# A change to a kernel

A Trainium2 kernel in Tile. Each change is traced through the code before it is run; then its result is given, and at the end why.

## The inputs

From the reference program:

~~~python
kernel_name = 'mk_perceiver_d4_seqx_r4_a4ad10'
~~~

The reference program's inputs, by name, type and shape:

~~~text
x: float32 [2, 256, 256]
ctx_1024: float32 [2, 4096, 256]
L0_xattn_edge_index: int32 [2, 16]
L0_xattn_Wq: float32 [256, 256]
L0_xattn_bq: float32 [256]
L0_xattn_Wk: float32 [256, 256]
L0_xattn_bk: float32 [256]
L0_xattn_Wv: float32 [256, 256]
L0_xattn_bv: float32 [256]
L0_attn_Wq: float32 [256, 256]
L0_attn_bq: float32 [256]
L0_attn_Wk: float32 [256, 256]
L0_attn_bk: float32 [256]
L0_attn_Wv: float32 [256, 256]
L0_attn_bv: float32 [256]
L0_attn_Wo: float32 [256, 256]
L0_attn_bo: float32 [256]
L0_ffn_w_gate: float32 [1024, 256]
L0_ffn_w_up: float32 [1024, 256]
L0_ffn_w_down: float32 [256, 1024]
L1_xattn_Wq: float32 [16, 256, 64]
L1_xattn_bq: float32 [16, 64]
L1_xattn_Wk: float32 [16, 256, 64]
L1_xattn_bk: float32 [16, 64]
L1_xattn_Wv: float32 [16, 256, 64]
L1_xattn_bv: float32 [16, 64]
L1_xattn_Wo: float32 [1024, 256]
L1_xattn_bo: float32 [256]
L1_attn_W_in: float32 [256, 1344]
L1_attn_conv_w: float32 [128, 1, 4]
L1_attn_conv_b: float32 [128]
L1_attn_W_dt: float32 [64, 512]
L1_attn_dt_bias: float32 [512]
L1_attn_A_log: float32 [512, 16]
L1_attn_D: float32 [512]
L1_attn_W_out: float32 [512, 256]
L1_ffn_weight_int8: int8 [256, 256]
L1_ffn_weight_scale: float32 [256, 1]
L1_ffn_bias: float32 [256]
L2_xattn_pe: float32 [512, 64]
L2_xattn_W_in: float32 [256, 256]
L2_xattn_b_in: float32 [256]
L2_xattn_g_ln: float32 [256]
L2_xattn_beta_ln: float32 [256]
L2_xattn_Wp1: float32 [64, 320]
L2_xattn_bp1: float32 [320]
L2_xattn_Wp2: float32 [320, 256]
L2_xattn_bp2: float32 [256]
L2_xattn_a: float32 [1]
L2_xattn_g1: float32 [256]
L2_xattn_be1: float32 [256]
L2_xattn_W1a: float32 [256, 512]
L2_xattn_b1a: float32 [512]
L2_xattn_W1b: float32 [512, 256]
L2_xattn_b1b: float32 [256]
L2_xattn_g2: float32 [256]
L2_xattn_be2: float32 [256]
L2_xattn_W2a: float32 [256, 512]
L2_xattn_b2a: float32 [512]
L2_xattn_W2b: float32 [512, 256]
L2_xattn_b2b: float32 [256]
L2_attn_Wq: float32 [256, 256]
L2_attn_Wk: float32 [256, 256]
L2_attn_Wv: float32 [256, 256]
L2_ffn_norm1_w: float32 [256]
L2_ffn_norm2_w: float32 [256]
L2_ffn_wq: float32 [256, 256]
L2_ffn_wk: float32 [256, 256]
L2_ffn_wv: float32 [256, 256]
L2_ffn_wo: float32 [256, 256]
L2_ffn_router_w: float32 [256, 8]
L2_ffn_sh_gate: float32 [256, 512]
L2_ffn_sh_up: float32 [256, 512]
L2_ffn_sh_down: float32 [512, 256]
L2_ffn_e_gate: float32 [8, 256, 512]
L2_ffn_e_up: float32 [8, 256, 512]
L2_ffn_e_down: float32 [8, 512, 256]
L3_xattn_w_q: float32 [256, 256]
L3_xattn_w_kv: float32 [256, 32]
L3_xattn_w_concat: float32 [256, 256]
L3_attn_gamma: float32 [256]
L3_attn_beta: float32 [256]
L3_attn_Wq: float32 [256, 256]
L3_attn_Wk: float32 [256, 256]
L3_attn_Wv: float32 [256, 256]
L3_attn_Wr: float32 [256, 256]
L3_attn_u_bias: float32 [16, 16]
L3_attn_v_bias: float32 [16, 16]
L3_attn_Wo: float32 [256, 256]
L3_attn_bo: float32 [256]
L3_attn_rel_pos_emb: float32 [2501, 256]
L3_ffn_gate_w: float32 [8, 256]
L3_ffn_gate_b: float32 [8]
L3_ffn_w1: float32 [8, 1024, 256]
L3_ffn_b1: float32 [8, 1024]
L3_ffn_w2: float32 [8, 256, 1024]
L3_ffn_b2: float32 [8, 256]
~~~

## The kernel

This version passes the check below. Parts that the changes do not touch are left out, as marked.

~~~python
from contextlib import ExitStack
from functools import partial
import numpy as np
import concourse.bass as bass
import concourse.tile as tile
from concourse import bass_isa, mybir
from concourse.bass import ds, ts
from concourse.masks import make_identity
F32 = mybir.dt.float32
BF16 = mybir.dt.bfloat16
I8 = mybir.dt.int8
U32 = mybir.dt.uint32
AF = mybir.ActivationFunctionType
ALU = mybir.AluOpType
AX = mybir.AxisListType
PSUM = bass.MemoryType.PSUM
DRAM = bass.MemoryType.DRAM
P = 128
B = 2
L = 256
D = 256
NT = B * L // P
NK = 4096
H = 16
KC = D // P
HK = NK // 2
# ... lines 27 to 46 left out
    both = np.stack([np.cos(ang), np.sin(ang)], 1).astype(np.float32)
# ... lines 48 to 85 left out
def _layout(a):
    f = {}
    ctx = a["ctx_1024"].reshape(B * NK, D)
# ... lines 89 to 144 left out
    cols = {
# ... lines 146 to 172 left out
    rows = {
# ... lines 174 to 182 left out
        at, n = {}, 0
# ... lines 184 to 190 left out
class Perceiver:
    def __init__(self, ctx, tc, dram, col_at, row_at):
        nc = self.nc = tc.nc
        self.tc, self.dram, self.col_at, self.row_at = tc, dram, col_at, row_at
        self.n_evac = 0
        pool = lambda **k: ctx.enter_context(tc.tile_pool(**k))
        self.const = pool(name="const", bufs=1)
        self.xp = pool(name="xp", bufs=2)
        self.wp = pool(name="wp", bufs=4)
        self.sm = pool(name="sm", bufs=4)
        self.ps = pool(name="ps", bufs=3, space=PSUM)
        self.psa = pool(name="psa", bufs=2, space=PSUM)
        self.ident = self.const.tile([P, P], F32, name="ident")
        make_identity(nc, self.ident)
        self.cols = self.const.tile(list(dram["cols"].shape), F32, name="cols")
        nc.sync.dma_start(self.cols, dram["cols"])
    def col(self, name, i=0):
        at, n = self.col_at[name]
        assert i < n
        return self.cols[:, at + i : at + i + 1]
    def colv(self, name):
        at, n = self.col_at[name]
        return self.cols[:, at : at + n]
    def row(self, pool, name):
        at, n = self.row_at[name]
# ... lines 216 to 223 left out
    def bank(self, shape, tag="mm"):
        return self.ps.tile(shape, F32, name=f"ps_{tag}", tag=tag)
    def acc(self, shape):
        return self.psa.tile(shape, F32, name="acc", tag="acc")
    def evac(self, out, in_):
        self.n_evac += 1
        if self.n_evac % 2:
            self.nc.scalar.copy(out, in_)
        else:
            self.nc.vector.tensor_copy(out, in_)
    def mm(self, out, pairs):
        for i, (lhsT, rhs) in enumerate(pairs):
            self.nc.tensor.matmul(out, lhsT, rhs, start=i == 0, stop=i == len(pairs) - 1)
    @staticmethod
    def in_turn(units):
        waiting = None
        for front, back in units:
            got = front()
            if waiting is not None:
                waiting[0](waiting[1])
            waiting = back, got
        waiting[0](waiting[1])
# ... lines 246 to 292 left out
    def linear(self, xT, w, add, out=None):
# ... lines 294 to 299 left out
    def plus_row(self, pool, x, row):
        y = pool.tile([P, NT, D], F32, name="xb", tag="xb")
        for t in range(NT):
            self.nc.gpsimd.tensor_add(y[:, t, :], x[:, t, :], row)
        return y
    def ctx_chunks(self, pool, b):
        out = []
        for c in range(4):
            t = pool.tile([P, KC, 1024], F32, name="ctxT", tag="ctxT")
            self.nc.sync.dma_start(t, self.dram["ctxT"][:, b * 4 + c])
            out.append(t)
        return out
    def ctx_softmax(self, pool, score, scale, shift=None):
        nc = self.nc
        mx = self.sm.tile([P, 8], F32, name="mx", tag="mx")
        halves = []
        for h in range(2):
            s = pool.tile([P, HK], F32, name="S", tag="S")
            for i in range(4):
                j = 4 * h + i
                ps = self.bank([P, 512])
                self.mm(ps, score(j))
                first, op = (scale, ALU.mult) if shift is None else (shift, ALU.add)
                nc.vector.tensor_scalar(
                    s[:, ts(i, 512)], ps, first, None, op, ALU.max, accum_out=mx[:, j : j + 1]
                )
            halves.append(s)
        nm = self.sm.tile([P, 1], F32, name="nm", tag="nm")
        nc.vector.tensor_reduce(nm, mx, AX.X, ALU.max, negate=True)
        k = 1.0
        if shift is not None:
            nc.vector.tensor_scalar_mul(nm, nm, scale)
            k = scale
        sums = self.sm.tile([P, 2], F32, name="sums", tag="sums")
        for h in range(2):
            nc.scalar.activation(halves[h], halves[h], AF.Exp, bias=nm, scale=k, accum_out=sums[:, h : h + 1])
        rec = self.sm.tile([P, 1], F32, name="rec", tag="rec")
        nc.vector.tensor_add(rec, sums[:, 0:1], sums[:, 1:2])
        nc.vector.reciprocal(rec, rec)
        return halves, rec
    def weigh(self, pool, halves, steps):
        nc = self.nc
        prev = None
        for g in range(8):
            ps = self.bank([P, 512], "tr")
            for i in range(4):
                k = 4 * g + i
                nc.tensor.transpose(ps[:, ts(i, P)], halves[k // 16][:, ts(k % 16, P)], self.ident)
            pt = pool.tile([P, 512], F32, name="PT", tag="PT")
            self.evac(pt, ps)
            if prev is not None:
                for i in range(4):
                    steps(4 * (g - 1) + i, prev[:, ts(i, P)])
            prev = pt
        for i in range(4):
            steps(28 + i, prev[:, ts(i, P)])
    def l0_xattn(self, x, cpool):
        nc = self.nc
        with ExitStack() as s:
            pool = s.enter_context(self.tc.tile_pool(name="l0x", bufs=1))
            pt_pool = s.enter_context(self.tc.tile_pool(name="l0x_pt", bufs=4))
            sp = s.enter_context(self.tc.tile_pool(name="l0x_s", bufs=4))
            np_ = s.enter_context(self.tc.tile_pool(name="l0x_c", bufs=4))
            wq, wk = self.weight("l0x_wq"), self.weight("l0x_wk")
            bv = self.row(pool, "l0x_bv")
            xnT = self.to_T(self.layernorm(x))
            qT = pool.tile([P, KC, NT * P], F32, name="qT")
# ... lines 367 to 381 left out
            units = []
            def unit(t, ctx):
                def front():
                    if t % 2 == 0:
                        ctx["T"] = self.ctx_chunks(cpool, t // 2)
                    return self.ctx_softmax(
                        sp,
                        lambda j: [
                            (qkT[:, k, ts(t, P)], ctx["T"][j // 2][:, k, ts(j % 2, 512)]) for k in range(KC)
                        ],
                        1.0 / 16.0,
                        shift=qb[:, t : t + 1],
                    )
                def back(got):
                    halves, rec = got
                    if t % 2 == 0:
                        ctx["rows"] = []
                        for c in range(4):
                            ct = np_.tile([P, 8, D], F32, name="ctx", tag="ctx")
                            nc.sync.dma_start(ct, self.dram["ctx"][:, ds(t // 2 * 32 + c * 8, 8)])
                            ctx["rows"].append(ct)
                    av = self.acc([P, D])
                    self.weigh(
                        pt_pool,
                        halves,
                        lambda k, blk: nc.tensor.matmul(
                            av, blk, ctx["rows"][k // 8][:, k % 8, :], start=k == 0, stop=k == 31
                        ),
                    )
                    nc.vector.tensor_scalar_mul(u[:, t, :], av, rec)
                return front, back
            for b in range(B):
                ctx = {}
                units += [unit(2 * b, ctx), unit(2 * b + 1, ctx)]
            self.in_turn(units)
            wv = self.weight("l0x_wv")
            uT = self.to_T(u, pool, "uT")
            return self.linear(uT, wv, self.plus_row(pool, x, bv))
    def proj_heads(self, pool, name, w, xT, biases=(None,)):
        outs = [pool.tile([P, 4, NT * P], F32, name=f"{name}{i}") for i in range(len(biases))]
        for c in range(4):
            ps = self.bank([P, NT * P])
            self.mm(ps, [(w[:, k, ts(c, P)], xT[:, k, :]) for k in range(KC)])
            for o, bias in zip(outs, biases):
                if bias is None:
                    self.evac(o[:, c, :], ps)
                else:
                    self.nc.vector.tensor_scalar_add(o[:, c, :], ps, self.col(bias, c))
        return outs
    def proj_tokens(self, pool, w, xT, bias=None):
        n = w.shape[2]
        y = pool.tile([P, NT, n], F32, name=f"tok{n}")
        for t in range(NT):
            ps = self.bank([P, n])
            self.mm(ps, [(xT[:, k, ts(t, P)], w[:, k, :]) for k in range(KC)])
            if bias is None:
                self.evac(y[:, t, :], ps)
            else:
                self.nc.vector.tensor_add(y[:, t, :], ps, bias)
        return y
    def rope_heads(self, pool, qk, interleaved):
        nc = self.nc
        tab = pool.tile([P, 2, 2, 8], F32, name="rope")
        nc.sync.dma_start(tab, self.dram["rope"])
        qT = pool.tile([P, 4, NT * P], F32, name="qT")
        kT = pool.tile([P, 4, NT * P], F32, name="kT")
        with self.tc.tile_pool(name="rope", bufs=4) as rp, self.tc.tile_pool(name="rope2", bufs=2) as rp2:
            padded = []
            for t in range(NT):
                v = qk[:, t, :].rearrange("p (h d) -> p h d", d=16)
                pad = rp.tile([P, 2 * H, 32], F32, name="pad")
# ... lines 453 to 460 left out
                shape = [P, 2 * H, 8]
                cos = tab[:, t % 2, 0, :].unsqueeze(1).to_broadcast(shape)
                sin = tab[:, t % 2, 1, :].unsqueeze(1).to_broadcast(shape)
                tmp = [rp2.tile(shape, F32, name=f"rt{i}", tag=f"rt{i}") for i in range(4)]
# ... lines 465 to 470 left out
                padded.append(pad.rearrange("p (s h) d -> p s (h d)", s=2))
            for s, dst in enumerate((qT, kT)):
                for c in range(4):
                    ps = self.bank([P, NT * P], "tr")
                    for t in range(NT):
                        nc.tensor.transpose(ps[:, ts(t, P)], padded[t][:, s, ts(c, P)], self.ident)
                    self.evac(dst[:, c, :], ps)
        return qT, kT
    def self_attention(self, pool, qT, kT, v, scale, extra=None):
        nc = self.nc
        z = pool.tile([P, NT, D], F32, name="z")
        with self.tc.tile_pool(name="sa_p", bufs=4) as sp, self.tc.tile_pool(name="sa_pt", bufs=4) as pp:
            def front(t):
                b = t // 2
                more = extra(t) if extra is not None else None
                nm = self.sm.tile([P, H], F32, name="nmh", tag="nmh")
                sums = self.sm.tile([P, H], F32, name="sumh", tag="sumh")
                halves = []
                for j in range(2):
                    pr = sp.tile([P, HK], F32, name="Pr", tag="Pr")
                    prh = pr.rearrange("p (h k) -> p h k", k=L)
                    for r in range(4):
                        ps = self.bank([P, 2, L])
                        rows = slice(32 * r, 32 * r + 16)
                        for i in range(2):
                            c = 2 * j + i
                            nc.tensor.matmul(
                                ps[:, i, :],
                                qT[rows, c, ts(t, P)],
                                kT[rows, c, ts(b, L)],
                                start=True,
                                stop=True,
                            )
                        src = ps
                        if more is not None:
                            src = prh[:, ds(r, 2, step=4), :]
                            nc.vector.tensor_add(src, ps, more[:, ds(8 * j + r, 2, step=4), :])
                        neg = nm[:, ds(8 * j + r, 2, step=4)]
                        nc.vector.tensor_reduce(neg, src, AX.X, ALU.max, negate=True)
                        nc.vector.tensor_scalar_mul(neg, neg, scale)
                        for i in range(2):
                            h = 8 * j + 4 * i + r
                            nc.scalar.activation(
                                prh[:, 4 * i + r, :],
                                src[:, i, :],
                                AF.Exp,
                                bias=nm[:, h : h + 1],
                                scale=scale,
                                accum_out=sums[:, h : h + 1],
                            )
                    halves.append(pr)
                rec = self.sm.tile([P, H], F32, name="rech", tag="rech")
                nc.vector.reciprocal(rec, sums)
                return halves, rec
            def back(t, got):
                halves, rec = got
                av = self.acc([P, D])
                def step(k, blk):
                    h, kt = divmod(k, 2)
                    nc.tensor.matmul(
                        av[:, ts(h, 16)], blk, v[:, t // 2 * 2 + kt, ts(h, 16)], start=kt == 0, stop=kt == 1
                    )
                self.weigh(pp, halves, step)
                nc.vector.tensor_mul(
                    z[:, t, :].rearrange("p (h d) -> p h d", d=16),
                    av.rearrange("p (h d) -> p h d", d=16),
                    rec.unsqueeze(2).to_broadcast([P, H, 16]),
                )
            self.in_turn([(partial(front, t), partial(back, t)) for t in range(NT)])
        return z
    def l0_attn(self, x):
        with self.tc.tile_pool(name="l0a", bufs=1) as pool:
            wqk, wv, wo = self.weight("l0a_wqk"), self.weight("l0a_wv"), self.weight("l0a_wo")
            bias = self.row(pool, "l0a_b")
            xnT = self.to_T(self.layernorm(x))
            qk = self.proj_tokens(pool, wqk, xnT, bias[:, 0:512])
            v = self.proj_tokens(pool, wv, xnT, bias[:, 512:768])
            qT, kT = self.rope_heads(pool, qk, interleaved=False)
            z = self.self_attention(pool, qT, kT, v, 0.25)
            zT = self.to_T(z, pool, "zT")
            return self.linear(zT, wo, self.plus_row(pool, x, bias[:, 768:1024]))
    def ternary(self, pool, name):
        nc = self.nc
        w = self.weight(name)
        n = w.shape[1] * w.shape[2]
        flat = w.rearrange("p k n -> p (k n)")
        part = self.sm.tile([P, 1], F32, name="part", tag="part")
        nc.vector.tensor_reduce(part, flat, AX.X, ALU.add, apply_absolute_value=True)
        total = self.sm.tile([P, 1], F32, name="total", tag="total")
        nc.gpsimd.partition_all_reduce(total, part, P, bass_isa.ReduceOp.add)
        mean = pool.tile([P, 1], F32, name=f"mean_{name}")
        nc.vector.tensor_scalar(mean, total, 1.0 / (P * n), 1e-5, ALU.mult, ALU.max)
        inv = self.sm.tile([P, 1], F32, name="winv", tag="winv")
        nc.vector.reciprocal(inv, mean)
        nc.vector.tensor_scalar(flat, flat, inv, ROUND, ALU.mult, ALU.add)
        nc.vector.tensor_scalar(flat, flat, ROUND, -1.0, ALU.subtract, ALU.max)
        q = pool.tile(list(w.shape), BF16, name=f"q_{name}")
        nc.vector.tensor_scalar_min(q.rearrange("p k n -> p (k n)"), flat, 1.0)
        return q, mean
    def act_quant(self, x):
        nc = self.nc
        step = self.sm.tile([P, NT], F32, name="step", tag="step")
        nc.vector.tensor_reduce(step, x, AX.X, ALU.max, apply_absolute_value=True)
        nc.vector.tensor_scalar_max(step, step, 1e-5)
        inv = self.sm.tile([P, NT], F32, name="sinv", tag="sinv")
        nc.vector.reciprocal(inv, step)
        nc.vector.tensor_scalar_mul(inv, inv, 127.0)
        nc.vector.tensor_scalar_mul(step, step, 1.0 / 127.0)
        for t in range(NT):
            nc.vector.tensor_scalar(x[:, t, :], x[:, t, :], inv[:, t : t + 1], ROUND, ALU.mult, ALU.add)
            nc.vector.tensor_scalar(x[:, t, :], x[:, t, :], ROUND, -128.0, ALU.subtract, ALU.max)
            nc.vector.tensor_scalar_min(x[:, t, :], x[:, t, :], 127.0)
        return step
    def l0_ffn(self, x):
        nc = self.nc
        with self.tc.tile_pool(name="l0f", bufs=1) as pool, self.tc.tile_pool(name="l0f2", bufs=3) as p2:
            wg, mg = self.ternary(pool, "l0f_wg")
            wu, mu = self.ternary(pool, "l0f_wu")
            wd, md = self.ternary(pool, "l0f_wd")
            xn = self.layernorm(x)
            sx = self.act_quant(xn)
            xT = self.to_T(xn, pool, "xqT", dtype=BF16)
            sg = self.sm.tile([P, NT], F32, name="sg", tag="sg")
            nc.vector.tensor_scalar_mul(sg, sx, mg)
            su = self.sm.tile([P, NT], F32, name="su", tag="su")
            nc.vector.tensor_scalar_mul(su, sx, mu)
            h = pool.tile([P, NT, 1024], F32, name="h")
            for t in range(NT):
                for j in range(2):
                    pg, pu = self.bank([P, 512]), self.bank([P, 512])
                    self.mm(pg, [(xT[:, k, ts(t, P)], wg[:, k, ts(j, 512)]) for k in range(KC)])
                    self.mm(pu, [(xT[:, k, ts(t, P)], wu[:, k, ts(j, 512)]) for k in range(KC)])
                    g = p2.tile([P, 512], F32, name="gate")
                    nc.scalar.activation(g, pg, AF.Silu, scale=sg[:, t : t + 1])
                    nc.vector.scalar_tensor_tensor(
                        h[:, t, ts(j, 512)], pu, su[:, t : t + 1], g, ALU.mult, ALU.mult
                    )
            sh = self.act_quant(h)
            hT = self.to_T(h, pool, "hqT", dtype=BF16)
            sd = self.sm.tile([P, NT], F32, name="sd", tag="sd")
            nc.vector.tensor_scalar_mul(sd, sh, md)
            y = self.xp.tile([P, NT, D], F32, name="xres", tag="xres")
            for t in range(NT):
                ps = self.bank([P, D])
                self.mm(ps, [(hT[:, k, ts(t, P)], wd[:, k, :]) for k in range(8)])
                nc.vector.scalar_tensor_tensor(y[:, t, :], ps, sd[:, t : t + 1], x[:, t, :], ALU.mult, ALU.add)
            return y
    def l1_xattn(self, x, cpool):
        nc = self.nc
# ... lines 620 to 717 stand in the diff
        nc.vector.scalar_tensor_tensor(e, v, -1.0, v, ALU.mult, ALU.max)
        nc.scalar.activation(e, e, AF.Exp, scale=-1.0)
        nc.vector.tensor_scalar_add(q, e, 2.0)
        nc.vector.reciprocal(q, q)
        nc.vector.tensor_mul(e, e, q)
        nc.vector.tensor_mul(q, e, e)
        nc.vector.tensor_scalar_mul(p, q, 1.0 / 15.0)
        for k in range(6, 0, -1):
            nc.vector.scalar_tensor_tensor(p, p, 1.0 / (2 * k + 1), q, ALU.add, ALU.mult)
        nc.vector.scalar_tensor_tensor(p, p, 1.0, e, ALU.add, ALU.mult)
        nc.vector.tensor_scalar_max(v, v, 0.0)
        nc.vector.scalar_tensor_tensor(out, p, 2.0, v, ALU.mult, ALU.add)
    def l1_attn(self, x):
        nc = self.nc
        T = NT * P
        with ExitStack() as s:
            pool = s.enter_context(self.tc.tile_pool(name="l1a", bufs=1))
            p3 = s.enter_context(self.tc.tile_pool(name="l1a3", bufs=3))
            win = pool.tile([P, KC, 1344], F32, name="win")
            nc.sync.dma_start(win, self.dram["l1a_win"])
            wdt = self.weight("l1a_wdt")
            wout = self.weight("l1a_wout")
            mats = {}
            for n in "egfx":
                src = self.dram[f"spread_{n}"]
                mats[n] = pool.tile(list(src.shape), F32, name=f"mat_{n}")
                nc.sync.dma_start(mats[n], src)
            xnT = self.to_T(self.layernorm(x))
            def project(at, n):
                ps = self.bank([n, T])
                self.mm(ps, [(win[:, k, at : at + n], xnT[:, k, :]) for k in range(KC)])
                return ps
            zs = pool.tile([P, 4, T], F32, name="zs")
            for j in range(4):
                nc.scalar.activation(zs[:, j, :], project(j * P, P), AF.Silu)
            xpad = pool.tile([P, B, L + 3], F32, name="xpad")
            nc.gpsimd.memset(xpad[:, :, 0:3], 0.0)
            nc.vector.tensor_copy(xpad[:, :, 3:], project(512, P).rearrange("p (b l) -> p b l", b=B))
            xc = pool.tile([P, B, L], F32, name="xc")
            nc.vector.tensor_scalar_mul(xc, xpad[:, :, 0:L], self.col("conv_w", 0))
            for k in range(1, 4):
                nc.vector.scalar_tensor_tensor(
                    xc, xpad[:, :, k : k + L], self.col("conv_w", k), xc, ALU.mult, ALU.add
                )
            nc.scalar.activation(xc, xc, AF.Silu, bias=self.col("conv_b"))
            bT = pool.tile([P, T], F32, name="bT")
            self.evac(bT, project(640, P))
            cT = pool.tile([P, 4, T], F32, name="cT")
            for j in range(4):
                self.evac(cT[:, j, :], project(768 + j * P, P))
            dtT = pool.tile([64, T], F32, name="dtT")
            self.evac(dtT, project(1280, 64))
            dt2 = self.sm.tile([P, 4], F32, name="dt2", tag="dt2")
            nc.vector.tensor_scalar_mul(dt2, self.colv("dt_bias"), 2.0)
            neg_a = pool.tile([P, 64], F32, name="neg_a")
            nc.scalar.activation(neg_a, self.colv("a_log"), AF.Exp)
# ... lines 774 to 776 left out
            for j in range(4):
# ... lines 778 to 782 left out
                self.evac(xr[:, j, :], ps)
# ... lines 784 to 787 left out
            for g in range(8):
                ps = self.bank([P, T])
                self.mm(ps, [(mats["f"][:, ts(g, P)], bT)])
                self.evac(bg[:, g, :], ps)
            yz = pool.tile([P, 4, T], F32, name="yz")
            for j in range(4):
                ys = self.acc([P, T])
                for i in range(16):
                    pd, px = self.bank([P, T]), self.bank([P, T], "tr")
# ... lines 797 to 800 left out
                    nc.scalar.activation(a, pd, AF.Exp, scale=neg_a[:, n : n + 1])
# ... lines 802 to 804 left out
                    for b in range(B):
                        nc.vector.tensor_tensor_scan(
                            h[:, ts(b, L)], a[:, ts(b, L)], bb[:, ts(b, L)], 0.0, ALU.mult, ALU.add
# ... lines 808 to 812 left out
                nc.vector.scalar_tensor_tensor(
                    yz[:, j, :], xr[:, j, :], self.col("ssm_d", j), ys, ALU.mult, ALU.add
# ... lines 815 to 817 left out
    def l1_ffn(self, x):
        nc = self.nc
        with self.tc.tile_pool(name="l1f", bufs=1) as pool:
            w8 = pool.tile([P, KC, D], I8, name="w8")
            nc.sync.dma_start(w8, self.dram["l1f_w"].bitcast(I8))
            w = pool.tile([P, KC, D], BF16, name="w")
            nc.vector.tensor_copy(w, w8)
            rows = self.row(pool, "l1f")
            xn = self.layernorm(x)
            part = self.sm.tile([P, 1], F32, name="part", tag="part")
            nc.vector.tensor_reduce(part, xn, AX.XY, ALU.max, apply_absolute_value=True)
            step = self.sm.tile([P, 1], F32, name="total", tag="total")
            nc.gpsimd.partition_all_reduce(step, part, P, bass_isa.ReduceOp.max)
            nc.vector.tensor_scalar(step, step, 1.0 / 127.0, 1e-5, ALU.mult, ALU.max)
            inv = self.sm.tile([P, 1], F32, name="winv", tag="winv")
            nc.vector.reciprocal(inv, step)
            nc.vector.tensor_scalar(xn, xn, inv, ROUND, ALU.mult, ALU.add)
# ... lines 835 to 837 left out
            xb = self.plus_row(pool, x, rows[:, D : 2 * D])
            y = self.xp.tile([P, NT, D], F32, name="xres", tag="xres")
            for t in range(NT):
                ps = self.bank([P, D])
                self.mm(ps, [(xT[:, k, ts(t, P)], w[:, k, :]) for k in range(KC)])
                nc.vector.scalar_tensor_tensor(y[:, t, :], ps, step, rows[:, 0:D], ALU.mult, ALU.mult)
                nc.vector.tensor_add(y[:, t, :], y[:, t, :], xb[:, t, :])
            return y
    def ffn2(self, pool, x, gain, shift, wa, ba, wb, row):
# ... lines 847 to 850 left out
        for c in range(4):
            ps = self.bank([P, NT * P])
            self.mm(ps, [(wa[:, k, ts(c, P)], yT[:, k, :]) for k in range(KC)])
            nc.scalar.activation(hT[:, c, :], ps, AF.Silu, bias=self.col(ba, c))
        out = pool.tile([P, NT, D], F32, name="ffn_out", tag="ffn_out")
        return self.linear(hT, wb, self.plus_row(pool, x, row), out=out)
    def l2_xattn(self, x):
        nc = self.nc
        with ExitStack() as s:
            pool = s.enter_context(self.tc.tile_pool(name="l2x", bufs=1))
            p2 = s.enter_context(self.tc.tile_pool(name="l2x2", bufs=2))
            cc = []
            for b in range(B):
                t = pool.tile([P, KC, 1024], F32, name=f"c{b}")
                nc.sync.dma_start(t, self.dram["ctxT"][:, 4 * b])
                cc.append(t)
            win = self.weight("l2x_win")
            rows = self.row(pool, "l2x")
            row = lambda i: rows[:, ts(i, D)]
            def const(name, src):
                t = pool.tile(list(src.shape), F32, name=name)
                nc.sync.dma_start(t, src)
                return t
            peT = const("peT", self.dram["l2x_pe"])
            wp1 = const("wp1", self.dram["l2x_wp1"])
            wp2 = const("wp2", self.dram["l2x_wp2"])
            fh = const("fh", self.dram["fh"])
            fz = const("fz", self.dram["fz"])
            finv = const("finv", self.dram["finv"])
            h1 = pool.tile([P, 3, 512], F32, name="h1")
            for c, n in enumerate((P, P, 64)):
                ps = self.bank([n, 512])
                self.mm(ps, [(wp1[:, c * P : c * P + n], peT)])
                nc.scalar.activation(h1[:n, c, :], ps, AF.Silu, bias=self.col("bp1", c)[:n])
            rate = self.sm.tile([P, 1], F32, name="rate", tag="rate")
            nc.scalar.activation(rate, self.col("decay"), AF.Exp)
            nc.vector.tensor_scalar_mul(rate, rate, -1.0)
            win_t = self.sm.tile([P, 4], F32, name="win_t", tag="win_t")
            nc.scalar.activation(win_t, self.colv("taps"), AF.Exp, scale=rate)
            filt = pool.tile([P, 2, 2, D], F32, name="filt")
            for u in range(2):
                for ph in range(2):
                    ps = self.bank([P, D])
                    cols = ds(2 * P * u + ph, P, step=2)
                    self.mm(ps, [(h1[:n, c, cols], wp2[:n, c, :]) for c, n in enumerate((P, P, 64))])
# ... lines 896 to 899 left out
            for c in range(5):
# ... lines 901 to 903 left out
                self.evac(fs[:, c], ps)
            zn = pool.tile([P, 16, D], F32, name="zn")
            for u in range(4):
                for b in range(B):
                    ps = self.bank([P, 2, D])
                    for ph in range(2):
                        cols = ds(2 * P * u + ph, P, step=2)
                        self.mm(ps[:, ph, :], [(cc[b][:, k, cols], win[:, k, :]) for k in range(KC)])
                    nc.vector.tensor_add(
                        zn[:, ts(2 * u + b, 2), :], ps, row(0).unsqueeze(1).to_broadcast([P, 2, D])
                    )
            self.layernorm(zn)
            for i in range(16):
                nc.gpsimd.tensor_mul(zn[:, i, :], zn[:, i, :], row(1))
                nc.gpsimd.tensor_add(zn[:, i, :], zn[:, i, :], row(2))
            conv = pool.tile([P, NT, D], F32, name="conv")
            for b in range(B):
                prods = []
                for c in range(2):
                    sp = []
                    for part in range(2):
                        ps = self.bank([P, 2, D])
                        self.mm(
                            ps,
                            [
                                (fz[:, u, ts(2 * part + c, P)], zn[:, ts(2 * u + b, 2), :])
# ... lines 930 to 932 left out
                        sp.append(ps)
                    re, im = sp
# ... lines 935 to 962 left out
    def l2_attn(self, x):
        with self.tc.tile_pool(name="l2a", bufs=1) as pool:
            wqk, wv = self.weight("l2a_wqk"), self.weight("l2a_wv")
            xnT = self.to_T(self.layernorm(x))
            qk = self.proj_tokens(pool, wqk, xnT)
            v = self.proj_tokens(pool, wv, xnT)
            qT, kT = self.rope_heads(pool, qk, interleaved=True)
# ... lines 970 to 973 left out
    def l2_ffn(self, x):
        nc = self.nc
        T = NT * P
        with ExitStack() as s:
            pool = s.enter_context(self.tc.tile_pool(name="l2f", bufs=1))
            p2 = s.enter_context(self.tc.tile_pool(name="l2f2", bufs=2))
            p3 = s.enter_context(self.tc.tile_pool(name="l2f3", bufs=3))
            wq, wk, wv = self.weight("l2f_wq"), self.weight("l2f_wk"), self.weight("l2f_wv")
# ... lines 982 to 988 left out
            zT = self.to_T(z, pool, "zT")
# ... lines 990 to 995 left out
            for t in range(NT):
                ps = self.bank([P, 8])
                self.mm(ps, [(h2T[:, k, ts(t, P)], router[:, k, :]) for k in range(KC)])
                nm = self.sm.tile([P, 1], F32, name="nm", tag="nm")
                nc.vector.tensor_reduce(nm, ps, AX.X, ALU.max, negate=True)
                pr = self.sm.tile([P, 8], F32, name="probs", tag="probs")
                tot = self.sm.tile([P, 1], F32, name="tot", tag="tot")
# ... lines 1003 to 1042 left out
        at = self.sm.tile([P, 8], U32, name="at", tag="at")
# ... lines 1044 to 1048 left out
    def l3_xattn(self, x, cpool):
        nc = self.nc
        with ExitStack() as s:
            pool = s.enter_context(self.tc.tile_pool(name="l3x", bufs=1))
            kp = s.enter_context(self.tc.tile_pool(name="l3x_k", bufs=2))
            pt_pool = s.enter_context(self.tc.tile_pool(name="l3x_pt", bufs=16))
            wq, wk, wv = self.weight("l3x_wq"), self.weight("l3x_wk"), self.weight("l3x_wv")
            xnT = self.to_T(self.layernorm(x))
            (qT,) = self.proj_heads(pool, "qT", wq, xnT)
            z = pool.tile([P, NT, D], F32, name="z")
            def keys(b):
                cT = self.ctx_chunks(cpool, b)
                kT = kp.tile([P, NK], F32, name="kT", tag="kT")
                for j in range(8):
                    ps = self.bank([P, 512])
                    self.mm(ps, [(wk[:, k, :], cT[j // 2][:, k, ts(j % 2, 512)]) for k in range(KC)])
                    nc.scalar.activation(kT[:, ts(j, 512)], ps, AF.Identity, bias=self.col("lead"))
                v = kp.tile([P, 32, 32], F32, name="v", tag="v")
                nc.gpsimd.memset(v[:, :, 16:17], 1.0)
                nc.gpsimd.memset(v[:, :, 17:32], 0.0)
                ps = self.bank([P, 32, 16])
                for kt in range(32):
                    self.mm(ps[:, kt, :], [(cT[kt // 8][:, k, ts(kt % 8, P)], wv[:, k, :]) for k in range(KC)])
                nc.vector.tensor_copy(v[:, :, 0:16], ps)
                return kT, v
            kv = {}
            def maxima(t):
                if t % 2 == 0:
                    kv[t // 2] = keys(t // 2)
                kT, _ = kv[t // 2]
                mx = self.sm.tile([P, 4, 4, 8], F32, name="mx4", tag="mx4", bufs=2)
                for c in range(4):
                    for j in range(8):
                        for r in (2, 3, 0, 1):
                            rows = slice(32 * r, 32 * r + 17)
# ... lines 1084 to 1103 left out
            def weighing(t):
                kT, v = kv[t // 2]
                q = ready.pop(t)
                av = self.acc([P, 512])
                for u in range(16):
                    pts = []
                    for kt in (2 * u, 2 * u + 1):
                        for r in range(4):
                            def one(kt=kt, r=r, pts=pts):
                                rows = slice(32 * r, 32 * r + 17)
# ... lines 1114 to 1117 left out
                                pt = pt_pool.tile([P, 512], F32, name="PT", tag="PT")
# ... lines 1119 to 1122 left out
                def last():
                    flush()
                    zT = pt_pool.tile([P, 512], F32, name="zT", tag="zT", bufs=1)
# ... lines 1126 to 1129 left out
                    heads = ps.rearrange("p c (r w) -> p (c r) w", w=32)
                    rec = self.sm.tile([P, H], F32, name="rech", tag="rech")
# ... lines 1132 to 1139 left out
            def flush(keep=0):
                while len(todo) > keep:
                    av, v, pts = todo.pop(0)
# ... lines 1143 to 1162 left out
            zT = self.to_T(z, pool, "zTT")
            return self.linear(zT, self.weight("l3x_wo"), x)
    def l3_attn(self, x):
        nc = self.nc
        with ExitStack() as s:
            pool = s.enter_context(self.tc.tile_pool(name="l3a", bufs=1))
            p2 = s.enter_context(self.tc.tile_pool(name="l3a2", bufs=2))
# ... lines 1170 to 1172 left out
            wq, wk = self.weight("l3a_wq"), self.weight("l3a_wk")
            xn = self.layernorm(self.layernorm(x), eps=1e-6)
            xnT = self.to_T(xn, gain="gamma", shift="beta")
# ... lines 1176 to 1180 left out
            def shifted(t):
                first = P if t % 2 == 0 else 0
                bd = p2.tile([P, H, W], F32, name="bd", tag="bd", bufs=1)
                for h in range(H):
                    rows = slice(32 * (h % 4), 32 * (h % 4) + 16)
# ... lines 1186 to 1193 left out
                back = p2.tile([P, H, L], F32, name="bd_shift", tag="bd_shift")
# ... lines 1195 to 1202 left out
        with self.tc.tile_pool(name="l3f", bufs=1) as pool, self.tc.tile_pool(name="l3f2", bufs=2) as p2:
# ... lines 1204 to 1245 left out
def perceiver(tc, dram, out, col_at, row_at, layers=LAYERS):
# ... lines 1247 to 1262 left out
    dram = {
        k[3:]: nc.dram_tensor(k, v.shape, mybir.dt.from_np(v.dtype), kind="ExternalInput").ap()
        for k, v in arrays.items()
    }
# ... lines 1267 to 1275 left out
~~~

## The check

Each version is built for the chip and then run in the instruction-level simulator with its race detector on. The run must end, and the outputs must be finite and agree with the reference within bounds. A version can fail by a data race, a semaphore race, a deadlock, NaN or inf, wrong values, a read of memory that it has not written, or a refusal by the build. The simulator fills memory that was never written with NaN and refuses most reads of bytes that still belong to an earlier tile. Tile gives a tile its slot at its first write; tiles of one tag take their slots in the order in which the code first writes them, while other ready work may be reordered; a deadlock over slots is found when the kernel is built.

## Change 1, to the kernel above

~~~diff
--- before.py
+++ after.py
@@ -620,98 +620,172 @@
         with ExitStack() as s:
             pool = s.enter_context(self.tc.tile_pool(name="l1x", bufs=1))
             p2 = s.enter_context(self.tc.tile_pool(name="l1x2", bufs=2))
-            pt_pool = s.enter_context(self.tc.tile_pool(name="l1x_pt", bufs=4))
-            sp = s.enter_context(self.tc.tile_pool(name="l1x_s", bufs=4))
+            pt_pool = s.enter_context(self.tc.tile_pool(name="l1x_pt", bufs=5))
+            sp = s.enter_context(self.tc.tile_pool(name="l1x_s", bufs=5))
             xnT = self.to_T(self.layernorm(x))
             wq, wk, wv, wo = (self.weight(f"l1x_w{n}") for n in "qkvo")
             rows = self.row(pool, "l1x_b")
-            xb = self.plus_row(pool, x, rows[:, 1024:1280])
             y = self.xp.tile([P, NT, D], F32, name="xres", tag="xres")
-            def keys(b, pr, got):
-                qT = p2.tile([P, L], F32, name="qT", tag="qT")
-                ps = self.bank([P, L])
-                self.mm(ps, [(wq[:, k, ts(pr, P)], xnT[:, k, ts(b, L)]) for k in range(KC)])
-                nc.vector.tensor_scalar_add(qT, ps, self.col("l1x_bq", pr))
-                got["q"], got["k"] = qT, []
-                for h in range(2):
-                    kh = p2.tile([P, HK], F32, name="kT", tag="kT")
-                    for i in range(4):
-                        j = 4 * h + i
-                        ps = self.bank([P, 512])
-                        self.mm(
-                            ps,
-                            [(wk[:, k, ts(pr, P)], got["ctx"][j // 2][:, k, ts(j % 2, 512)]) for k in range(KC)],
+            for t in range(NT):
+                nc.gpsimd.tensor_add(y[:, t, :], x[:, t, :], rows[:, 1024:1280])
+            class Unit:
+                def __init__(self, b, c, pr, batch, half):
+                    self.b, self.c, self.pr, self.batch, self.half = b, c, pr, batch, half
+            def begin(u):
+                if u.c == 0 and u.pr == 0:
+                    B_ = u.batch
+                    B_["q"] = pool.tile([P, 8, L], F32, name="qT", tag="qT")
+                    for pr in range(8):
+                        ps = self.bank([P, L], "tr")
+                        self.mm(ps, [(wq[:, k, ts(pr, P)], xnT[:, k, ts(u.b, L)]) for k in range(KC)])
+                        nc.vector.tensor_scalar_add(B_["q"][:, pr, :], ps, self.col("l1x_bq", pr))
+                    B_["z"] = pool.tile([P, 2, 1024], F32, name="z", tag="z")
+                    B_["nm"] = p2.tile([P, 2, 2, H], F32, name="nm2", tag="nm2")
+                    B_["sum"] = p2.tile([P, 2, 2, H], F32, name="sum2", tag="sum2")
+                    B_["zT"] = pool.tile([P, 8, L], F32, name="zT", tag="zT")
+                if u.pr == 0:
+                    u.half["ctx"] = []
+                    for i in range(2):
+                        t = cpool.tile([P, KC, 1024], F32, name="ctxT", tag="ctxT", bufs=3)
+                        nc.sync.dma_start(t, self.dram["ctxT"][:, u.b * 4 + u.c * 2 + i])
+                        u.half["ctx"].append(t)
+                u.k = p2.tile([P, HK], F32, name="kT", tag="kT")
+            def keys(u, i):
+                ps = self.bank([P, 512], "tr")
+                self.mm(
+                    ps, [(wk[:, k, ts(u.pr, P)], u.half["ctx"][i // 2][:, k, ts(i % 2, 512)]) for k in range(KC)]
+                )
+                nc.scalar.activation(u.k[:, ts(i, 512)], ps, AF.Identity, bias=self.col("l1x_bk", u.pr))
+            def values(u, g):
+                if g == 0:
+                    u.v = p2.tile([P, 16, P], F32, name="v", tag="v")
+                ps = self.bank([P, 4, P], "tr")
+                for i in range(4):
+                    kt = 4 * g + i
+                    self.mm(
+                        ps[:, i, :],
+                        [(u.half["ctx"][kt // 8][:, k, ts(kt % 8, P)], wv[:, k, ts(u.pr, P)]) for k in range(KC)],
+                    )
+                self.evac(u.v[:, ts(g, 4), :], ps)
+            def scores(u, d):
+                qt, j = divmod(d, 4)
+                if d == 0:
+                    u.s = {}
+                if j == 0:
+                    u.mx = self.sm.tile([P, 2, 4], F32, name="mx2", tag="mx2")
+                    for hh in range(2):
+                        u.s[qt, hh] = sp.tile([P, HK], F32, name="S", tag="S")
+                got = []
+                for hh in range(2):
+                    part = slice(64 * hh, 64 * hh + 64)
+                    ps = self.bank([P, 512])
+                    nc.tensor.matmul(
+                        ps, u.batch["q"][part, u.pr, ts(qt, P)], u.k[part, ts(j, 512)], start=True, stop=True
+                    )
+                    got.append(ps)
+                for hh in range(2):
+                    nc.vector.tensor_scalar(
+                        u.s[qt, hh][:, ts(j, 512)], got[hh], 1.0, None, ALU.mult, ALU.max,
+                        accum_out=u.mx[:, hh, j : j + 1],
+                    )
+                if j == 3:
+                    heads = ts(u.pr, 2)
+                    nm, sums = u.batch["nm"][:, u.c, qt, heads], u.batch["sum"][:, u.c, qt, heads]
+                    nc.vector.tensor_reduce(nm, u.mx, AX.X, ALU.max, negate=True)
+                    for hh in range(2):
+                        nc.scalar.activation(
+                            u.s[qt, hh], u.s[qt, hh], AF.Exp, bias=nm[:, hh : hh + 1],
+                            accum_out=sums[:, hh : hh + 1],
                         )
-                        nc.scalar.activation(kh[:, ts(i, 512)], ps, AF.Identity, bias=self.col("l1x_bk", pr))
-                    got["k"].append(kh)
-            def values(pr, got):
-                got["v"] = []
-                for h in range(2):
-                    vh = p2.tile([P, 16, P], F32, name="v", tag="v")
-                    for g in range(4):
-                        ps = self.bank([P, 4, P])
-                        for i in range(4):
-                            kt = 16 * h + 4 * g + i
-                            self.mm(
-                                ps[:, i, :],
-                                [
-                                    (got["ctx"][kt // 8][:, k, ts(kt % 8, P)], wv[:, k, ts(pr, P)])
-                                    for k in range(KC)
-                                ],
-                            )
-                        self.evac(vh[:, ts(g, 4), :], ps)
-                    got["v"].append(vh)
-            def unit(b, pr, hh, qt, batch, pair):
-                part = slice(64 * hh, 64 * hh + 64)
-                def front():
-                    if (hh, qt) == (0, 0):
-                        if pr == 0:
-                            batch["ctx"] = self.ctx_chunks(cpool, b)
-                            batch["z"] = p2.tile([P, 2, 1024], F32, name="z", tag="z", bufs=1)
-                        pair["ctx"] = batch["ctx"]
-                        keys(b, pr, pair)
-                    return self.ctx_softmax(
-                        sp, lambda j: [(pair["q"][part, ts(qt, P)], pair["k"][j // 4][part, ts(j % 4, 512)])], 1.0
-                    )
-                def back(got):
-                    halves, rec = got
-                    if (hh, qt) == (0, 0):
-                        values(pr, pair)
-                    av = self.acc([P, 64])
-                    self.weigh(
-                        pt_pool,
-                        halves,
-                        lambda k, blk: nc.tensor.matmul(
-                            av, blk, pair["v"][k // 16][:, k % 16, part], start=k == 0, stop=k == 31
-                        ),
-                    )
-                    cols = slice(pr * P + 64 * hh, pr * P + 64 * hh + 64)
-                    nc.vector.scalar_tensor_tensor(
-                        batch["z"][:, qt, cols], av, rec, rows[:, cols], ALU.mult, ALU.add
-                    )
-                    if (pr, hh, qt) == (7, 1, 1):
-                        finish(b, batch["z"])
-                return front, back
-            def finish(b, z):
-                zT = pool.tile([P, 8, L], F32, name="zT", tag="zT")
-                for g in range(4):
-                    ps = self.bank([P, 2, L], "tr")
+            def turn(u, d):
+                u.pt = []
+                for hh in range(2):
+                    ps = self.bank([P, 2, 2, P], "tr")
                     for i in range(2):
                         for qt in range(2):
-                            nc.tensor.transpose(ps[:, i, ts(qt, P)], z[:, qt, ts(2 * g + i, P)], self.ident)
-                    self.evac(zT[:, ts(g, 2), :], ps)
+                            nc.tensor.transpose(ps[:, i, qt, :], u.s[qt, hh][:, ts(2 * d + i, P)], self.ident)
+                    pt = pt_pool.tile([P, 2, L], F32, name="PT", tag="PT")
+                    self.evac(pt, ps.rearrange("p i t q -> p i (t q)"))
+                    u.pt.append(pt)
+                return d, u.pt
+            def weigh(u, d, pts):
+                if d == 0:
+                    u.av = self.acc([P, L])
+                for i in range(2):
+                    for hh in range(2):
+                        part = slice(64 * hh, 64 * hh + 64)
+                        kt = 2 * d + i
+                        nc.tensor.matmul(u.av[part], u.v[:, kt, part], pts[hh][:, i, :], start=kt == 0, stop=kt == 15)
+            def end(u):
+                zc = p2.tile([P, L], F32, name="zc", tag="zc")
+                self.evac(zc, u.av)
+                ps = self.bank([P, 2, P], "tr")
                 for qt in range(2):
-                    t = 2 * b + qt
-                    ps = self.bank([P, D])
-                    self.mm(ps, [(zT[:, c, ts(qt, P)], wo[:, c, :]) for c in range(8)])
-                    nc.vector.tensor_add(y[:, t, :], ps, xb[:, t, :])
+                    nc.tensor.transpose(ps[:, qt, :], zc[:, ts(qt, P)], self.ident)
+                z = u.batch["z"][:, :, ts(u.pr, P)]
+                if u.c == 0:
+                    self.evac(z, ps)
+                    return
+                heads = ts(u.pr, 2)
+                nm, sums = u.batch["nm"][:, :, :, heads], u.batch["sum"][:, :, :, heads]
+                both = [P, 2, 2, 2]
+                low = self.sm.tile([P, 2, 2], F32, name="low", tag="low")
+                nc.vector.tensor_tensor(low, nm[:, 0], nm[:, 1], ALU.min)
+                w = self.sm.tile(both, F32, name="wh", tag="wh")
+                for c in range(2):
+                    nc.vector.tensor_sub(w[:, c], low, nm[:, c])
+                nc.scalar.activation(w, w, AF.Exp)
+                tot = self.sm.tile(both, F32, name="tot2", tag="tot2")
+                nc.vector.tensor_mul(tot, w, sums)
+                nc.vector.tensor_add(low, tot[:, 0], tot[:, 1])
+                nc.vector.reciprocal(low, low)
+                for c in range(2):
+                    nc.vector.tensor_mul(w[:, c], w[:, c], low)
+                shape = [P, 2, 2, 64]
+                split = lambda v: v.rearrange("p t (h d) -> p t h d", d=64)
+                zn = p2.tile([P, 2, P], F32, name="zn2", tag="zn2")
+                nc.vector.tensor_mul(split(zn), split(ps), w[:, 1].unsqueeze(3).to_broadcast(shape))
+                nc.vector.tensor_mul(split(z), split(z), w[:, 0].unsqueeze(3).to_broadcast(shape))
+                nc.vector.tensor_add(zn, zn, z)
+                nc.gpsimd.tensor_add(zn, zn, rows[:, ts(u.pr, P)].unsqueeze(1).to_broadcast([P, 2, P]))
+                ps = self.bank([P, 2, P], "tr")
+                for qt in range(2):
+                    nc.tensor.transpose(ps[:, qt, :], zn[:, qt, :], self.ident)
+                self.evac(u.batch["zT"][:, u.pr, :], ps.rearrange("p t q -> p (t q)"))
+                if u.pr == 7:
+                    for qt in range(2):
+                        t = 2 * u.b + qt
+                        ps = self.bank([P, D], "tr")
+                        self.mm(ps, [(u.batch["zT"][:, c, ts(qt, P)], wo[:, c, :]) for c in range(8)])
+                        nc.vector.tensor_add(y[:, t, :], ps, y[:, t, :])
             units = []
             for b in range(B):
                 batch = {}
-                for pr in range(8):
-                    pair = {}
-                    units += [unit(b, pr, hh, qt, batch, pair) for hh in range(2) for qt in range(2)]
-            self.in_turn(units)
+                for c in range(2):
+                    half = {}
+                    units += [Unit(b, c, pr, batch, half) for pr in range(8)]
+            n = len(units)
+            for i in range(-2, n):
+                now, soon, later = (units[k] if 0 <= k < n else None for k in (i, i + 1, i + 2))
+                if later is not None:
+                    begin(later)
+                waiting = None
+                for d in range(8):
+                    if soon is not None:
+                        scores(soon, d)
+                    if later is not None and d % 2 == 0:
+                        keys(later, d // 2)
+                    if now is not None:
+                        got = turn(now, d)
+                    if soon is not None and d % 2 == 1:
+                        values(soon, d // 2)
+                    if now is not None:
+                        if waiting is not None:
+                            weigh(now, *waiting)
+                        waiting = got
+                if now is not None:
+                    weigh(now, *waiting)
+                    end(now)
             return y
     def softplus(self, out, v, e, q, p):
         nc = self.nc
~~~

### Trace

1. Hunks in order.
 - `l1x_pt` and `l1x_s` go from 4 to 5 slots. The residual plus bias moves from `xb` into `y`.
 - `Unit` and `begin`: `qT`, `z` and `zT` in `pool` (bufs=1); `nm2`, `sum2` and `kT` in `p2` (bufs=2); `ctxT` with `bufs=3`; eight q projections through `tr` banks.
 - `keys` and `values`: `tr` banks, half a context (2048 keys) at a time.
 - `scores`: `mm` banks, four `S` tiles per unit, `mx2`.
 - `turn` and `weigh`: `tr` banks, `PT`, `acc`. `end`: merge of two halves, `zT`, output product.
 - Driver: 32 units (2 batches x 2 halves x 8 pairs), `i` from -2 to 31, with `now`=i, `soon`=i+1, `later`=i+2.

2. Residual: `nc.gpsimd.tensor_add(y[:, t, :], x[:, t, :], rows[:, 1024:1280])` has SBUF operands only. Later `tensor_add(y, ps, y)` on Vector has one PSUM input and writes the same range in place. The row is written before, by `self.row`. Closed.

3. PSUM total: `ps` has bufs=3 for each of `mm` and `tr`, and `psa` has 2, so 3+3+2 = 8 banks. Shapes: `[P, 2, 2, P]` fp32 is 512 values, one bank; `[P, 4, P]` likewise; `acc([P, L])` is 1 KiB, within a bank. It fits.

4. Accumulation in `weigh`: hh=0 writes partitions 0-63 of `u.av`, hh=1 writes 64-127, and both groups are open in one bank. Does one start clear the other's bits? The Trainium skill's PSUM page gives the cleared region as bank x 32-partition quadrants written; the halves use quadrants 0-1 and 2-3, so neither touches the other. The contraction runs over all 128 rows, so both are full-row tiles. Fine.

5. Merge: `nm` holds the negated maximum per half, `low` = min of the two = minus the overall maximum, and w = exp(low - nm_c) = exp(max_c - M). The denominator is the sum of w*sums, and its reciprocal scales both w. `zn` uses w[:,1] on the c=1 product, `z` uses w[:,0] on the stored c=0 product. The index [P, c, qt, head] matches `u.batch["nm"][:, u.c, qt, heads]`. The values are right. `tensor_mul(split(zn), split(ps), ...)` has one PSUM tensor.

6. Context slots, at the change of half, i=6: `soon`=7 (pr 7), `later`=8. Old chunks take 2 of 3 slots and new chunk 0 takes the third. New chunk 1 is first read by `keys(later, 2)` at d=4. Old chunk 0 is last read by `values(soon, 1)` (kt 4..7) at d=3. The freed slot arrives in time. Whether `bufs=3` on this tag is accepted beside the size of `cpool` rests on lines left out.

7. Key slots: `kT` has 2. At iteration i `soon.k` is being read, `later.k` takes the slot of `now.k`, whose last reader `scores(now, 7)` stood in iteration i-1. `v`: `soon.v` takes the slot of the unit before `now`. Both are free without anything from the present iteration.

8. `S` slots: 5. At i=0, unit 0 holds four `S` tiles, and each is read by every `turn(now, d)` up to d=7 (`u.s[qt, hh][:, ts(2 * d + i, P)]`). `scores(soon, 0)` first writes two more: the hh=0 tile gets slot 5, the hh=1 tile is the sixth and waits until `turn(now, 7)` has read. Does this alone lock? `turn(now, ...)` needs `tr` banks, `PT` slots and evacuations. Before it in `tr` order stand `keys(later, ...)` and `values(soon, ...)`, which by step 7 do not need `scores(soon)`. The transposes are ready work and may pass the stalled Vector write. So in an ordinary iteration the stall resolves once `turn(now, 7)` is placed, at the price of overlap.

9. The change of batch is i=14: `now`=14, `soon`=15 (b=0, c=1, pr=7), `later`=16 (b=1, c=0, pr=0). `begin(later)` runs first, makes a new `qT` with `pool.tile([P, 8, L], F32, name="qT", tag="qT")`, and projects:
 `ps = self.bank([P, L], "tr")`, then `tensor_scalar_add(B_["q"][:, pr, :], ps, ...)`, eight times.
 `pool` is `l1x` with bufs=1. Who still reads the old `qT`? `scores(15, d)` for d=0..7, through `u.batch["q"][part, u.pr, ts(qt, P)]`, all in this same iteration and after `begin`. So the first write of the new `qT` must wait for `scores(15, 7)`.

10. What do the eight projections hold while waiting? Matmuls for pr=0, 1, 2 can fill the three `tr` banks; none can be evacuated, since the evacuation writes the new `qT`. The fourth projection finds no bank. Every later `tr` tile stands behind these in first-write order, including all banks of `turn(14, 0..7)`.

11. Can `scores(15, 7)` be reached without `turn(14, ...)`? Its K was filled in iteration 13 and `mm` is a separate tag. But unit 14 holds four `S` tiles; unit 15 gets only one slot, for (qt 0, hh 0). Tile (qt 0, hh 1) needs a release from unit 14, which comes only after `turn(14, 7)`. At d=4 two further tiles would be needed as well.
 The chain is: new `qT` waits for `scores(15, 7)`; that waits for an `S` slot; that waits for `turn(14, 7)`; that waits for a `tr` bank; that waits for the projections' evacuation into the new `qT`. It closes on itself.

12. Can reordering break it? First writes within `tr` keep code order, so `turn(14, 0)` cannot precede the q projections, and there are eight of those for three banks. `S` tiles of unit 14 are released only after reads that all need `tr` banks. No choice of ready work opens the cycle.

13. Other single-slot tiles: `z` of batch 1 is first written in `end(16)`, after `end(15)` has finished with the old one. `zT` of batch 1 is first written at unit 24, after the output product of unit 15. `nm2` and `sum2` have two slots for two batches. `PT`: two per `turn`, with one pair pending while the next is made, so 4 of 5. None adds a cycle.

14. Weighing: arithmetic, PSUM zero regions and context rotation hold. The ring at i=14 between the single `qT` slot, five `S` slots and three `tr` banks is fixed by the counts on every schedule, and slot deadlock is found at build, before any value exists. A refusal over space or the `bufs=3` override is only possible, on unseen lines. The forecast is a deadlock.

Verdict before the run: it deadlocks (chance of passing: 4 in 100).

### Result

The version deadlocked.

~~~text
DeadlockException: Deadlock detected!
Tile w_l1a_wdt_11045 (needed by I-11046, InstDMACopy from kernel.py::222) is waiting for a slot of tag 'w' of pool 'wp' (bufs=4); all of that tag's slots are held by w_l1x_wk_1961, w_l1x_wo_1965, w_l1x_wq_1959, w_l1x_wv_1963.
Tile ctxT_6079 (needed by I-6080, InstDMACopy from kernel.py::650) is waiting for a slot of tag 'ctxT' (without tag= or offset=, a tile's tag is its name) of pool 'l1_xattn_ctx' (bufs=3); all of that tag's slots are held by ctxT_3764, ctxT_3766, ctxT_6077.
Tile S_6084 (needed by I-6090, InstTensorScalarPtr from kernel.py::687) is waiting for a slot of tag 'S' (without tag= or offset=, a tile's tag is its name) of pool 'l1x_s' (bufs=5); all of that tag's slots are held by S_5753, S_5754, S_5881, S_5882, S_6083.
Tile qT_6040 (needed by I-6044, InstTensorScalarPtr from kernel.py::641) is waiting for a slot of tag 'qT' (without tag= or offset=, a tile's tag is its name) of pool 'l1x' (bufs=1); all of that tag's slots are held by qT_1974.
Tile ps_tr_6053 (needed by I-6054, InstMatmult from kernel.py::236) is waiting for a slot of tag 'tr' of pool 'ps' (bufs=3); all of that tag's slots are held by ps_tr_6041, ps_tr_6045, ps_tr_6049.
Tile ps_mm_6173 (needed by I-6174, InstMatmult from kernel.py::682) is waiting for a slot of tag 'mm' of pool 'ps' (bufs=3); all of that tag's slots are held by ps_mm_6087, ps_mm_6111, ps_mm_6147.
If the tiles on a line above must be live at the same time, raise bufs= for their tag or give some of them another tag.
  line 1347, in kernel: nc, arrays = build(inputs)
  line 1342, in build: with tile.TileContext(nc) as tc:
~~~

## Trying a fix

Steps 9 to 12 found this ring. `qT_6040` waits for `qT_1974`; the three named `tr` banks hold its projections; `S_6084` is unit 15's second score tile, beside `S_6083` and unit 14's four. Projecting just before the new batch's first score puts the old `qT`'s readers ahead and needs no added space.

~~~diff
--- before.py
+++ after.py
@@ -635,9 +635,4 @@
                 if u.c == 0 and u.pr == 0:
                     B_ = u.batch
-                    B_["q"] = pool.tile([P, 8, L], F32, name="qT", tag="qT")
-                    for pr in range(8):
-                        ps = self.bank([P, L], "tr")
-                        self.mm(ps, [(wq[:, k, ts(pr, P)], xnT[:, k, ts(u.b, L)]) for k in range(KC)])
-                        nc.vector.tensor_scalar_add(B_["q"][:, pr, :], ps, self.col("l1x_bq", pr))
                     B_["z"] = pool.tile([P, 2, 1024], F32, name="z", tag="z")
                     B_["nm"] = p2.tile([P, 2, 2, H], F32, name="nm2", tag="nm2")
@@ -672,4 +667,10 @@
                 if d == 0:
                     u.s = {}
+                    if u.c == 0 and u.pr == 0:
+                        u.batch["q"] = pool.tile([P, 8, L], F32, name="qT", tag="qT")
+                        for pr in range(8):
+                            ps = self.bank([P, L], "tr")
+                            self.mm(ps, [(wq[:, k, ts(pr, P)], xnT[:, k, ts(u.b, L)]) for k in range(KC)])
+                            nc.vector.tensor_scalar_add(u.batch["q"][:, pr, :], ps, self.col("l1x_bq", pr))
                 if j == 0:
                     u.mx = self.sm.tile([P, 2, 4], F32, name="mx2", tag="mx2")
~~~

The new `qT` is now first written at i=15, after `scores(15, 7)` and `turn(14, 7)` in code order. Its projections therefore wait only on work whose `tr` banks come earlier. No slot count or tile size grows. The fifth `S` slot still forces a wait in each iteration, but `turn(now, 7)` can release it. The remaining risk is a later fault that this deadlock hid, such as a space limit or a value error. Chance of passing: 85 in 100.

The patched version passed the check.

The pass confirms that the order of the first writes closed the ring: slot counts and tile sizes are unchanged. It does not measure spare space, and the patched version was not run on a chip. The patch cures the fault. It gives up the early projection: batch 1's queries are made at `i`=15, directly before their first score, instead of at `i`=14. A second `qT` slot takes 8 KiB more per partition, more than the pools leave as they stand; not run.

## Why change 1 failed

The rule that decides is in the statement about Tile under "The check": tiles of one tag are first written in code order, so no ready transpose can take a `tr` bank ahead of the waiting projections.

Before the change, `keys` made one `[P, L]` query tile per pair in `p2`, with `bufs=2`. A new one took the slot of the pair before last, whose scores all stood earlier in the code. The projections used `mm` banks, apart from the `tr` banks of the transposes.

On a chip. The build stops while the instructions are being ordered, so no program exists and nothing reaches a chip.

The trace in hindsight. The forecast of a deadlock was right, and steps 9 to 12 decided it.

Step 6 left open whether `bufs=3` for `ctxT` is accepted. The message shows pool `l1_xattn_ctx` at `bufs=3` and the build reaching slot ordering, and the patched version passes with it. Step 8 held that the `S` stall alone resolves in ordinary iterations; the patched version keeps five `S` slots and passes, which bears that out. The waits for `w_l1a_wdt_11045`, `ctxT_6079` and `ps_mm_6173`, which the trace did not list, went with the ring and likely followed from it.

To carry over. When a software pipeline prepares the next batch ahead of the current one, check at the batch change each tile whose tag has no free slot while work that comes later in the code still reads the old one. Then count how many banks of a shared tag its refill holds in front of the work that would free the other slots.
